# A change to a kernel

A Trainium2 kernel in raw Bass. Each change is traced through the code before it is run; then its result is given, and at the end why.

## The inputs

The reference program's inputs, by name, type and shape:

~~~text
x: float32 [4, 256, 256]
fside_BxS2xS2_0: float32 [4, 256, 256]
ctx_1024: float32 [4, 256, 128]
L0_attn_Wq: float32 [256, 256]
L0_attn_bq: float32 [256]
L0_attn_Wk: float32 [64, 256]
L0_attn_bk: float32 [64]
L0_attn_Wv: float32 [64, 256]
L0_attn_bv: float32 [64]
L0_attn_Wo: float32 [256, 256]
L0_attn_bo: float32 [256]
L0_attn_q_gain: float32 [16]
L0_ffn_w1: float32 [1024, 256]
L0_ffn_b1: float32 [1024]
L0_ffn_w2: float32 [256, 1024]
L0_ffn_b2: float32 [256]
L1_attn_Wq: float32 [256, 256]
L1_attn_Wkv_down: float32 [64, 256]
L1_attn_Wk_up: float32 [256, 64]
L1_attn_Wv_up: float32 [256, 64]
L1_attn_Wo: float32 [256, 256]
L1_xattn_Wq: float32 [128, 128]
L1_xattn_bq: float32 [128]
L1_xattn_Wk: float32 [128, 128]
L1_xattn_bk: float32 [128]
L1_ffn_gate_w: float32 [8, 256]
L1_ffn_w1: float32 [8, 352, 256]
L1_ffn_w2: float32 [8, 256, 176]
~~~

## The kernel

This version passes the check below. Parts that the changes do not touch are left out, as marked.

~~~python
import concourse.bass as bass
from concourse import mybir
from contextlib import ExitStack
def post_ln_decoder_two_layers(nc: bass.Bass, t: dict, out: bass.AP):
    F32 = mybir.dt.float32
    BF16 = mybir.dt.bfloat16
    F32R = mybir.dt.float32r
    I32 = mybir.dt.int32
    ALU = mybir.AluOpType
    ACT = mybir.ActivationFunctionType
    X = mybir.AxisListType.X
    P = 128
    B, S, D = t["x"].shape
    TT = B * S // P
    DC = D // P
    H, HD = 16, 16
# ... lines 17 to 27 left out
    CX = t["ctx_1024"].shape[2]
# ... lines 29 to 35 left out
    Q_EPS = 1e-6
    MAGIC = 12582912.0
    RSQRT_SEED = 0x5F3759DF
    with ExitStack() as ctx:
        def sb(name, shape, dt=F32):
            return ctx.enter_context(nc.sbuf_tensor(name, shape, dt))
        def sem(name):
            return ctx.enter_context(nc.semaphore(name))
        PS = ctx.enter_context(nc.psum_tensor("PS", [P, 8, 512], F32))
        def bank(i, cols=512, off=0, rows=P):
            return PS[0:rows, i, off:off + cols]
# ... lines 47 to 50 left out
        xT = sb("xT", [P, DC, B * S])
# ... lines 52 to 55 left out
        exponents = sb("exponents", [P, 2, B * DC])
# ... lines 57 to 77 left out
        ctxT = sb("ctxT", [P, B, S])
# ... lines 79 to 94 left out
        xmx = sb("xmx", [P, B, 2])
        xsm = sb("xsm", [P, B, 2])
        tsum = sb("tsum", [P, 2])
        tthr = sb("tthr", [P, 2, 2])
        amx = sb("amx", [P, 2, B * DC])
        qs = sb("qs", [P, 4, B * DC])
# ... lines 101 to 109 left out
        with nc.sbuf_tensor("arena", [P, ARENA], F32) as arena:
            pass
        arena_r = ctx.enter_context(nc.sbuf_tensor("arena_r", [P, ARENA], F32R))
        def carve(off, shape, dt=F32):
            n = 1
            for k in shape[1:]:
                n *= k
            words = n if dt == F32 else n // 2
            assert off + words <= ARENA, (off, shape)
            v = arena[0:shape[0], off:off + words]
            if dt != F32:
                v = v.bitcast(dt)
            names = "abcdef"[:len(shape) - 1]
            if len(shape) > 2:
                v = v.rearrange(f"p ({' '.join(names)}) -> p {' '.join(names)}",
                                **{names[i]: shape[i + 1] for i in range(len(shape) - 1)})
            return v
# ... lines 127 to 144 left out
        Qh = carve(0, [P, B, H, S], BF16)
        Kh = carve(8192, [P, B, H, S], BF16)
        qst = carve(16384, [P, 2, 2 * H * STK], BF16)
        kst = carve(19456, [P, 2, 2 * H * STK], BF16)
        Kh0 = carve(8192, [P, B, KV0, S], BF16)
        kst0 = carve(19456, [P, 2, 2 * KV0 * STK], BF16)
        res4 = [words_of(xb_words, 0, [P, 2, 2, D]), words_of(V1_words, 3072, [P, 2, 2, D])]
        rem = carve(22528, [P, 2, 2 * 2 * H * HD])
# ... lines 153 to 158 left out
        f_nat = carve(10240, [P, B, 2, D])
        c_nat = carve(12288, [P, B, 2, CX])
        w1n = carve(13312, [P, FCH, D])
        w1t = carve(15360, [P, FCH, D], BF16)
        w2n = carve(20224, [P, DC, FF])
        w2t = carve(13312, [P, DC, FF], BF16)
        tmpw = carve(24576, [P, 2048], BF16)
        absw = carve(1024, [P, 2048], BF16)
        wq1n = carve(16384, [P, DC, D])
        wo1n = carve(16896, [P, DC, D])
        wdn = carve(17408, [LAT, D])
        wkun = carve(17664, [P, 2, DC, LAT])
        xwn = carve(17920, [P, 2, CX])
        gwn = carve(18176, [E, D])
        m1n = carve(16384, [P, 2, EC, D])
        m2n = carve(22016, [P, DC, E * EI])
        mw1H = [carve_parts(0, [P, 2, EC * P]), carve_parts(2816, [P, 2, EC * P])]
        mw1L = [carve_parts(8192, [P, 2, EC * P]), carve_parts(11008, [P, 2, EC * P])]
        mw2H = carve_parts(16384, [P, EC, D])
        mw2L = carve_parts(19200, [P, EC, D])
        mw2f = words_of(PT_words, 0, [P, EC, D])
        fT = carve(19456, [P, B, DC, S])
        xqk = carve(0, [P, 2, B * S])
        xP = words_of(xb_words, 0, [P, B, 2, S])
        wq0n = carve(0, [P, DC + 1, D])
        wo0n = carve(24576, [P, DC, D])
        xw = carve(0, [P, B, 2, DC, S])
        q32 = carve(8192, [P, 2, 4, D])
        q16 = carve(10240, [P, 2, 4, D], BF16)
        qT = carve(11264, [P, B, 2, DC, S], BF16)
        wbc = carve(15360, [P, 2, D])
        hh = carve(15872, [P, 2, 2, D])
        sg = carve(16896, [P, 2, 2, D // 2])
        aa = carve(17408, [P, B, 2, D // 2])
        aT = carve(18432, [P, B, S])
        xw2 = carve(0, [P, B, 2, S])
# ... lines 195 to 197 left out
        h32 = carve(4096, [P, 2, 512])
# ... lines 199 to 209 left out
        w_loaded = {k: sem(f"{k}_loaded") for k in
                    ("ident", "const", "tables", "l0", "wo0", "f", "c", "w1", "w2", "l1", "xw", "gate", "m1", "m2")}
# ... lines 212 to 218 left out
        v_step = sem("v_step")
# ... lines 220 to 222 left out
        xT_ready = sem("xT_ready")
# ... lines 224 to 226 left out
        ratio_ready = sem("ratio_ready")
        root_ready = sem("root_ready")
        kept = sem("kept_by_causality")
        row_scales_ready = sem("row_scales_ready")
        sums_inverted = sem("context_sums_inverted")
# ... lines 232 to 242 left out
        A = [{k: sem(f"l{L}_{k}") for k in
              ("proj", "proj_read", "lat", "lat_ready", "v_ready", "hi", "rem", "mid", "lo", "squared", "stk_tr",
               "sq", "ev_act", "ev_dve", "smax", "mx", "mst", "mtr", "mT", "mrow", "sT", "pT", "av", "os", "ot2", "on",
               "otr", "OT")} for L in range(2)]
        Q = {k: sem(f"q_{k}") for k in
             ("xw", "nat", "q32", "q16", "qtr", "qT", "h", "wtr", "wbc", "hh", "sg", "aa", "atr", "aT",
              "xw2", "nat2", "q32b", "q16b", "qtr2", "qT2", "wtr2", "wbc2")}
        Fs = {k: sem(f"f_{k}") for k in ("up", "gelu", "parts", "down")}
        Xs = {k: sem(f"x_{k}") for k in ("proj", "qk", "en", "mx", "exp", "norm", "tr", "attT")}
        Ms = {k: sem(f"m_{k}") for k in ("logit", "lg", "exp", "comb", "ctr", "GB", "gu", "sg", "um", "am", "high", "parts")}
# ... lines 253 to 255 left out
        G = []
# ... lines 257 to 263 left out
        for b in range(0, B, 2):
            group([c_nat[:, b + k, r, :] for k in range(2) for r in range(2)],
                  ctxT[:, b:b + 2, :].rearrange("p a b -> p (a b)"), P, 512, False, "c")
        group([xwn[:, k, :] for k in range(2)], xwT[:, :, :].rearrange("p a b -> p (a b)"), P, 256, False, "xw")
# ... lines 268 to 281 left out
        for b in range(B):
            group([f_nat[:, b, r, dc * P:(dc + 1) * P] for dc in range(DC) for r in range(2)],
                  fT[:, b, :, :].rearrange("p a b -> p (a b)"), P, 512, False, "f")
        NGM = len(G)
# ... lines 286 to 305 left out
        def copied_out(eng, upto):
            for name, s_ in (("act", wt_act), ("dve", wt_dve)):
                n = sum(p[1] == name for p in PLAN[:upto])
                if n:
                    eng.wait_ge(s_, n)
# ... lines 311 to 344 left out
        def turned(stage, b):
            return XT_ORDER.index((stage, b)) + 1
# ... lines 347 to 358 left out
        def beside(L, step, g):
            lo, hi = (NG0, NGM) if L == 0 else (NGM, NG2)
# ... lines 361 to 372 left out
        def late_loads(sp):
            w = w_loaded
            sp.wait_ge(A[0]["stk_tr"], B * TG[0])
            sp.dma_start(xwn[:, 0, :], t["L1_xattn_Wq"]).then_inc(w["xw"], 16)
            sp.dma_start(xwn[:, 1, :], t["L1_xattn_Wk"]).then_inc(w["xw"], 16)
# ... lines 378 to 398 left out
        Q_SLOTS = {"hi": (0, 3, 1), "mid": (3, 5, 1), "lo": (5, 6, 1)}
        K_SLOTS = {"hi": (1, 6, 2), "mid": (2, 5, 2), "lo": (0, 1, 1)}
# ... lines 401 to 403 left out
        def stack(L, u, which, part):
# ... lines 405 to 411 left out
            lo, hi, st = (Q_SLOTS if which == "q" else K_SLOTS)[part]
# ... lines 413 to 457 left out
        def quant_transposes2(pe, b):
            if b == 0:
                pe.wait_ge(Xs["attT"], B)
# ... lines 461 to 468 left out
        def _(sp):
# ... lines 470 to 490 left out
            sp.wait_ge(A[1]["lo"], TT)
# ... lines 492 to 504 left out
        def _(pool):
            w = w_loaded
            count = {}
            def alone(ins, signal=p_step):
                count[signal.name] = count.get(signal.name, 0) + 1
                ins.then_inc(signal, 1)
                pool.wait_ge(signal, count[signal.name])
            alone(pool.memset(ones[:, :], 1.0), ones_set)
            alone(pool.memset(roundup[:, :], MAGIC), ones_set)
            alone(pool.memset(exponents[:, 0, :], -0.5))
            alone(pool.memset(exponents[:, 1, :], 0.5))
            alone(pool.memset(V1[:, :, :, HD:VW], 1.0), ones_set)
            alone(pool.memset(Kh0[MROW:MROW + 3, :, :, :].rearrange("p a b c -> p (a b c)"), -1.0), krow_set)
            def residual_bias(stage, bias):
                if stage == 2:
                    pool.wait_ge(Xs["tr"], B)
                for b in range(B):
# ... lines 522 to 526 left out
                        pool.wait_ge(x_normed, 4 * stage + b - 4 + 1)
                    for k in range(2):
                        alone(pool.tensor_tensor(xb[:, 2 * b + k, :], x[:, 2 * b + k, :], bias[:, :], ALU.add),
                              xb_ready if k else p_step)
            residual_bias(0, bo)
            def inverse_deviations(stage, b):
                n = normed(stage, b) // 2 + 1
# ... lines 534 to 543 stand in the diff
                                          ALU.is_lt)
            for n in range(B * NG):
                pool.wait_ge(A[0]["pT"], 3 * n + 2)
                diagonal = PT[:, n % 2, 0:1024].rearrange("p (h s) -> p h s", h=HG)[:, :, 0:P]
                pool.affine_select(diagonal, diagonal, pattern=[[0, HG], [1, P]], compare_op=ALU.is_ge, fill=0.0, base=0,
                                   channel_multiplier=-1).then_inc(kept, 1)
                pool.wait_ge(A[0]["pT"], 3 * n + 3)
                diagonal = PT[:, n % 2, 1024:1536].rearrange("p (h s) -> p h s", h=HG)
                pool.affine_select(diagonal, diagonal, pattern=[[0, HG], [1, P]], compare_op=ALU.is_ge, fill=0.0, base=0,
                                   channel_multiplier=-1).then_inc(kept, 1)
                if n < 2:
                    pool.wait_ge(thr_ready, 1)
                    alone(below(0, 1024 * n, 1024 * n + 1024), low_ready)
                elif 9 <= n < 11:
                    pool.wait_ge(thr_ready, 2)
                    pool.wait_ge(tern_ready, 1)
# ... lines 560 to 576 stand in the diff
            inverse_deviations(2, 0)
            inverse_deviations(2, 2)
            pool.wait_ge(x_normed, 12)
            alone(pool.memset(Kh[MROW:MROW + 3, :, :, :].rearrange("p a b c -> p (a b c)"), -1.0), krow_set)
            inverse_deviations(3, 0)
            inverse_deviations(4, 0)
            inverse_deviations(3, 2)
            for b in range(2):
                bs = slice(b * S, (b + 1) * S)
                pool.wait_ge(xT_ready, turned(5, b))
                alone(pool.tensor_tensor(xL[5][:, :, bs], xT[:, :, bs], xH[5][:, :, bs].bitcast(F32), ALU.subtract),
                      x_low0)
            for k in range(NG2, len(G)):
                pool.wait_ge(wt_act, PLAN[k][2])
                high, low, full = G[k][1]
                alone(pool.tensor_tensor(low, full, high.bitcast(F32), ALU.subtract), mw2_low)
# ... lines 593 to 596 left out
        def _(act):
# ... lines 598 to 606 left out
            def evac_xT(stage, lo=0, hi=B):
                for b in range(lo, hi):
                    act.wait_ge(xtr_done, turned(stage, b))
                    if stage in xH:
                        copy(xH[stage][:, :, b * S:(b + 1) * S], bank(xT_bank(stage, b)).rearrange("p (c s) -> p c s", c=DC))
                    copy(xT[:, :, b * S:(b + 1) * S], bank(xT_bank(stage, b)).rearrange("p (c s) -> p c s", c=DC))\
                        .then_inc(xT_ready, 1)
# ... lines 614 to 620 left out
            def attn_front(L):
# ... lines 622 to 647 left out
                for b in range(B):
# ... lines 649 to 654 left out
                    if b == 0:
                        evac_xT(3, 2, 4)
# ... lines 657 to 671 left out
            def hi_part(L, u):
# ... lines 673 to 677 left out
                for which in "qk":
                    dst = stack(L, u, which, "hi")
# ... lines 680 to 687 left out
                last.then_inc(a["hi"], 1)
# ... lines 689 to 698 left out
            def exponentials(L, n, j):
# ... lines 700 to 703 left out
                nc.scalar.activation(PT[:, n % 2, 512 * j:512 * (j + 1)], bank(3 + j), ACT.Exp, scale=NEG_SCALE)\
                    .then_inc(a["pT"], 1)
            def attn_back(L):
# ... lines 707 to 723 left out
                if L == 1:
                    evac_xT(4, 0, 2)
                copy_outputs(L, B * NG - 1)
                copy_OT(L, B - 1)
                if L == 0:
                    evac_xT(1, 0, 2)
            evac_groups(act, copy, 0, NG0 - 1, "act")
            evac_xT(0)
            attn_front(0)
            attn_back(0)
            for n in range(2):
                for k in range(2):
                    act.wait_ge(bias_loaded, 16 * 4)
# ... lines 737 to 747 stand in the diff
            def integers(b):
                act.wait_ge(row_scales_ready, b + 1)
                if b >= 2:
                    act.wait_ge(Q["q16"], b - 1)
                k = 2 * (b % 2)
                for i in range(4):
                    ins = nc.scalar.activation(q32[:, b % 2, i, :], PS[:, k + i // 2, (i % 2) * D:(i % 2 + 1) * D], ACT.Identity,
                                               bias=roundup[:, 0:1], scale=rrq[:, b, i:i + 1])
                ins.then_inc(Q["q32"], 1)
            def copy_qT(b):
                act.wait_ge(Q["qtr"], b + 1)
                copy(qT[:, b].rearrange("p a b c -> p (a b c)"), bank16(4 + b % 2)).then_inc(Q["qT"], 1)
            def copy_row_scales(b):
                act.wait_ge(Q["wtr"], b + 1)
                if b >= 2:
                    act.wait_ge(Q["hh"], b - 1)
                copy(wbc[:, b % 2, :], bank(b % 2, D)).then_inc(Q["wbc"], 1)
            def silu(b):
                act.wait_ge(Q["hh"], b + 1)
# ... lines 767 to 786 stand in the diff
                act.wait_ge(Q["atr"], b + 1)
                copy(aT[:, b, :], bank(2 + b % 2, S)).then_inc(Q["aT"], 1)
            for b in range(B):
                act.wait_ge(Xs["tr"], b + 1)
                copy(attT[:, b, :, :].rearrange("p a b -> p (a b)"), bank(4 + b % 2)).then_inc(Xs["attT"], 1)
            def integers2(b):
                act.wait_ge(Q["q32b"], b + 1)
                nc.scalar.activation(q16[:, b % 2, :, 0:CX], q32[:, b % 2, :, 0:CX], ACT.Copy, bias=-MAGIC)\
# ... lines 795 to 798 left out
            def copy_row_scales2(b):
# ... lines 800 to 802 left out
                copy(wbc[:, b % 2, :], bank(b % 2, D)).then_inc(Q["wbc2"], 1)
# ... lines 804 to 810 left out
            evac_xT(2, 0, 1)
            integers2(3)
            evac_xT(2, 1, 2)
# ... lines 814 to 817 left out
            for n in range(2 * FCH):
                if n == AT_XT + 1:
                    evac_xT(2, 2, 4)
# ... lines 821 to 829 left out
            evac_xT(3, 0, 2)
# ... lines 831 to 833 left out
            evac_xT(5, 0, 2)
            def router_exp(pair):
                act.wait_ge(Ms["lg"], pair + 1)
                tl = slice(4 * pair, 4 * pair + 4)
                nc.scalar.activation(gp[:, tl, :], gl[:, tl, :], ACT.Exp).then_inc(Ms["exp"], 1)
# ... lines 839 to 844 left out
            for n in range(2 * EC):
# ... lines 846 to 849 left out
                if n == 1:
                    evac_xT(4, 2, 4)
# ... lines 852 to 854 left out
                if n == AT_LOGITS - 1:
                    evac_xT(5, 2, 4)
# ... lines 857 to 859 left out
        def _(dve):
            v = nc.vector
            steps = [0]
            def link(ins):
                steps[0] += 1
                ins.then_inc(v_step, 1)
                dve.wait_ge(v_step, steps[0])
            def rsqrt(y, a, tmp):
                link(v.tensor_scalar(y.bitcast(I32), a.bitcast(I32), 1, None, ALU.logical_shift_right))
                link(v.tensor_scalar(y.bitcast(I32), y.bitcast(I32), -1.0, float(RSQRT_SEED), ALU.mult, ALU.add))
                for _ in range(3):
                    link(v.tensor_tensor(tmp, y, y, ALU.mult))
                    link(v.scalar_tensor_tensor(tmp, tmp, -0.5, a, ALU.mult, ALU.mult))
                    link(v.scalar_tensor_tensor(y, tmp, 1.5, y, ALU.add, ALU.mult))
# ... lines 874 to 881 left out
            def tile_stats(stage, b):
# ... lines 883 to 887 left out
                for i in range(2):
                    ins = v.bn_stats(stat[:, 2 * (b % 2) + i, :], r[:, b % 2, i, :])
                if b % 2:
                    link(ins)
            def norm_stats(stage, b):
                if (stage, b) != (5, 2):
                    tile_stats(stage, b)
                    tile_stats(stage, b + 1)
                for i in range(4):
                    ins = v.bn_aggr(mv[:, i, :], stat[:, i, :])
                ins.then_inc(variances, 1)
            def norm_apply(stage, b):
                r = sums_of(stage, b)
                dve.wait_ge(rstd_ready, normed(stage, b) // 2 + 1)
                for i in range(4):
                    ins = v.tensor_scalar(x[:, 2 * b + i, :], r[:, i // 2, i % 2, :], mv[:, i, 0:1], rstd[:, i:i + 1],
                                          ALU.subtract, ALU.mult)
                    if i % 2:
                        ins.then_inc(x_normed, 1)
            def norm_pair(stage, b):
                norm_stats(stage, b)
                norm_apply(stage, b)
            def rem_part(L, u):
                a = A[L]
                if u >= 2:
                    dve.wait_ge(a["lo"], u - 1)
                dve.wait_ge(a["hi"], u + 1)
                for which in "qk":
                    hi = stack(L, u, which, "hi")[:, :, 0, :]
                    src = part_source(L, u, which)
                    dst = remainder(L, u, which)
                    if L == 0:
                        nh = H if which == "q" else KVH[0]
                        for half in range(2):
                            ins = v.tensor_tensor(dst[:, half * nh:(half + 1) * nh], src[:, half],
                                                  hi[:, half * nh:(half + 1) * nh], ALU.subtract)
                    else:
                        ins = v.tensor_tensor(dst, src, hi, ALU.subtract)
                ins.then_inc(a["rem"], 1)
            def lo_part(L, u):
                a = A[L]
                dve.wait_ge(a["mid"], u + 1)
                for which in "qk":
                    mid = stack(L, u, which, "mid")[:, :, 0, :]
                    ins = v.tensor_tensor(stack(L, u, which, "lo")[:, :, 0, :], remainder(L, u, which), mid, ALU.subtract)
                ins.then_inc(a["lo"], 1)
# ... lines 934 to 940 left out
            def thresholds():
                for k in range(2):
# ... lines 943 to 945 left out
                    v.tensor_scalar(tthr[:, k, 1:2], tthr[:, k, 0:1], -1.0, None, ALU.mult).then_inc(thr_ready, 1)
# ... lines 947 to 963 left out
            def normed_queries_and_keys(b0):
# ... lines 965 to 968 left out
                link(v.tensor_reduce(qss[:, :], sq.rearrange("p (h d) -> p h d", d=HD), X, ALU.add))
                link(v.tensor_scalar(qss[:, :], qss[:, :], 1.0 / HD, RMS_EPS, ALU.mult, ALU.add))
                rsqrt(qrs[:, :], qss[:, :], qnt[:, :])
                rq = qrs[:, :].rearrange("p (t h) -> p t h", t=4)[:, :, 0:H]
                link(v.tensor_tensor(rq, rq, gain[:, :].unsqueeze(1).to_broadcast([P, 4, H]), ALU.mult))
                q3 = q2.rearrange("p (h d) -> p h d", d=HD)
                link(v.tensor_tensor(q3, q3, qrs[:, :].unsqueeze(2).to_broadcast([P, 4 * HEADS0, HD]), ALU.mult))
            def rotate(b):
                a = A[0]
                if b >= 2:
                    dve.wait_ge(a["lo"], b - 1)
                hf = HD // 2
                for k in range(2):
# ... lines 982 to 985 left out
                    v.tensor_tensor(ri, qi, cos, ALU.mult)
                    v.tensor_tensor(si[:, :, 0:hf], qi[:, :, hf:HD], s1, ALU.mult)
                    ins = v.tensor_tensor(si[:, :, hf:HD], qi[:, :, 0:hf], s2, ALU.mult)
                link(ins)
# ... lines 990 to 1025 left out
            def row_maxima(L, b, g, m, between):
# ... lines 1027 to 1029 left out
                v.tensor_reduce(mx[:, b % 2, 0, HG * g:HG * g + HG],
                                bank(set_).rearrange("p (h s) -> p h s", h=HG), X, ALU.max).then_inc(a["mx"], 1)
# ... lines 1032 to 1034 left out
                v.tensor_reduce(mx[:, b % 2, 1, HG * g:HG * g + HG],
                                PS[:, set_ + 1:set_ + 3, :].rearrange("p a (h s) -> p (a h) s", h=2), X, ALU.max)\
                    .then_inc(a["mx"], 1)
            def divide_outputs(L, j):
# ... lines 1039 to 1042 left out
                link(v.reciprocal(rsum[:, j % 2], o[:, :, :, HD]))
                if b >= 2 and g == 0:
                    dve.wait_ge(a["otr"], b - 1)
                v.tensor_tensor(on[:, b % 2, :, HG * HD * g:HG * HD * (g + 1)]
                                .rearrange("p t (h d) -> p t h d", h=HG), o[:, :, :, 0:HD],
                                rsum[:, j % 2].unsqueeze(3).to_broadcast([P, 2, HG, HD]),
                                ALU.mult).then_inc(a["on"], 1)
            def channel_maxima(b):
                dve.wait_ge(xT_ready, turned(1, b))
# ... lines 1052 to 1057 stand in the diff
            def attention_residual(L, b):
                dve.wait_ge(y_ready, 4 * 2 * L + b + 1)
                if L == 0:
                    dve.wait_ge(xb_ready, b + 1)
                add_residual(3 * L, b, bank(7).rearrange("p (t d) -> p t d", t=2), xb if L == 0 else x)
            def evac_parts(lo, hi):
                for k in range(lo, hi):
# ... lines 1065 to 1069 left out
            def low_x(stage, lo, hi):
                for b in range(lo, hi):
                    bs = slice(b * S, (b + 1) * S)
                    dve.wait_ge(xT_ready, turned(stage, b))
                    v.tensor_tensor(xL[stage][:, :, bs], xT[:, :, bs], xH[stage][:, :, bs].bitcast(F32),
                                    ALU.subtract).then_inc(x_low, 1)
            def attn_back(L):
                a = A[L]
                for step in range(STEPS):
                    for g in range(NG):
# ... lines 1080 to 1101 left out
                            divide_outputs(L, n - 1)
                        if L == 0 and step == B and g in (0, 3):
                            ternary(g // 3)
                        if g == 2 and step == LAG + 2:
                            norm_stats(3 * L, 0)
                        elif g == 0 and step == LAG + 3:
# ... lines 1108 to 1140 stand in the diff
                ins = v.reciprocal(rrq[:, b, :], rsc[:, b, :])
                if ready is v_step:
                    link(ins)
                else:
                    ins.then_inc(ready, 1)
            def whole_numbers(b):
                dve.wait_ge(Q["q32"], b + 1)
# ... lines 1148 to 1175 stand in the diff
                    dve.wait_ge(Q["aa"], b - 1)
                for i in range(2):
# ... lines 1178 to 1186 stand in the diff
            def round2(b):
                dve.wait_ge(Q["nat2"], b + 1)
                nat = bank(b).rearrange("p (t d) -> p t d", t=4)
                row_scales(b, nat)
                if b >= 2:
                    dve.wait_ge(Q["q16b"], b - 1)
                for i in range(4):
                    ins = v.tensor_scalar(q32[:, b % 2, i, 0:CX], nat[:, i, :], rrq[:, b, i:i + 1], MAGIC, ALU.mult, ALU.add)
                ins.then_inc(Q["q32b"], 1)
            def quantised_residual(b):
                dve.wait_ge(y_ready, 4 * 1 + b + 1)
                dve.wait_ge(Q["wbc2"], b + 1)
                for i in range(2):
                    ins = v.scalar_tensor_tensor(y2[:, b % 2, i, :], bank(6 + b if b < 2 else b, D, i * D), rsc[:, b, i:i + 1],
                                                 wbc[:, b % 2, :], ALU.mult, ALU.mult)
                ins.then_inc(y_done, 1)
# ... lines 1203 to 1209 left out
            norm_pair(1, 0)
# ... lines 1211 to 1213 left out
            for n in range(2 * FCH + 1):
# ... lines 1215 to 1220 left out
                elif n == 1:
                    norm_stats(1, 2)
                elif n == 3:
                    norm_apply(1, 2)
                elif n == AT_XT + 1:
                    low_x(2, 2, 4)
                elif n == FCH + 2:
                    norm_stats(2, 0)
                elif n == FCH + 4:
                    norm_apply(2, 0)
# ... lines 1231 to 1236 left out
            norm_pair(2, 2)
            attn_front(1)
            attn_back(1)
            def router(pair, parts=(0, 1, 2)):
# ... lines 1241 to 1250 left out
                if 0 in parts:
                    dve.wait_ge(Ms["logit"], pair + 1)
                    lg = bank(4 + 2 * pair, 4 * E).rearrange("p (t e) -> p t e", e=E)
                    link(v.tensor_reduce(largest, lg, X, ALU.max))
                    v.tensor_tensor(gl_, lg, bc(largest), ALU.subtract).then_inc(Ms["lg"], 1)
                    dve.wait_ge(Ms["exp"], pair + 1)
                    link(v.tensor_reduce(total, gp_, X, ALU.add))
                    link(v.reciprocal(total, total))
                    link(v.tensor_tensor(gp_, gp_, bc(total), ALU.mult))
                for j, cur in enumerate((gp_, gq_)):
                    if j in parts:
                        link(v.tensor_reduce(tops[j], cur, X, ALU.max))
                        link(v.tensor_tensor(gr_, cur, bc(tops[j]), ALU.is_equal))
                        link(v.tensor_tensor(gr_, gr_, ordb, ALU.mult))
                        link(v.tensor_reduce(first, gr_, X, ALU.max))
                        link(v.tensor_tensor(picked[j], gr_, bc(first), ALU.is_equal))
                        if j == 0:
                            link(v.scalar_tensor_tensor(flat(gq_), flat(picked[0]), -2.0, flat(gp_), ALU.mult, ALU.add))
                if 2 in parts:
                    link(v.tensor_tensor(picked[0], picked[0], picked[1], ALU.add))
                    link(v.tensor_tensor(both, tops[0], tops[1], ALU.add))
                    link(v.reciprocal(both, both))
                    link(v.tensor_tensor(picked[0], picked[0], gp_, ALU.mult))
                    link(v.tensor_tensor(gq_, picked[0], bc(both), ALU.mult))
# ... lines 1275 to 1279 left out
            def gated(n):
                blk = n // EC
                dve.wait_ge(Ms["gu"], n + 1)
                dve.wait_ge(Ms["GB"], blk + 1)
                if n >= 2:
                    dve.wait_ge(Ms["parts"], n - 1)
                v.tensor_tensor(um[:, n % 2, :], bank(2 * (n % 2) + 1), GB[:, blk * 512:(blk + 1) * 512],
                                ALU.mult).then_inc(Ms["um"], 1)
                dve.wait_ge(Ms["um"], n + 1)
                dve.wait_ge(Ms["sg"], n + 1)
                v.tensor_tensor(am[:, n % 2, :], sgm[:, n % 2, :], um[:, n % 2, :], ALU.mult).then_inc(Ms["am"], 1)
# ... lines 1291 to 1333 left out
        def _(pe):
            mm = nc.tensor.matmul
            def transpose_x(stage, lo=0, hi=B):
                for b in range(lo, hi):
                    if stage == 0:
                        pe.wait_ge(x_rest_loaded if b else x_loaded, 16)
                    else:
                        pe.wait_ge(x_normed, normed(stage - 1, b))
                    if stage == 2 and b < 2:
                        pe.wait_ge(y_done, b + 1)
                    elif stage == 3 and b < 2:
                        pe.wait_ge(xT_ready, turned(2, b + 2))
                    elif stage == 4 and b < 2:
                        copied_out(pe, NG2)
                    elif stage == 4:
                        pe.wait_ge(xT_ready, turned(5, b - 2))
                    elif stage == 5 and b < 2:
                        pe.wait_ge(out_read, 16)
                    elif stage == 5:
                        pe.wait_ge(context_read, b + 1)
                    elif b >= 2:
                        pe.wait_ge(xT_ready, turned(stage, b - 2))
                    for c in range(DC):
                        for k in range(2):
                            last = nc.tensor.transpose(bank(xT_bank(stage, b), P, c * S + k * P),
                                                       x[:, 2 * b + k, c * P:(c + 1) * P], ident[:, :])
                    last.then_inc(xtr_done, 1)
            def context(b):
                pe.wait_ge(xT_ready, turned(4, b))
                if b >= 2:
                    pe.wait_ge(xT_ready, turned(4, 3))
# ... lines 1365 to 1370 left out
            def project(L):
                a = A[L]
                def latents(n):
                    pe.wait_ge(xT_ready, turned(3, 2 * n + 1))
# ... lines 1375 to 1381 left out
                def project_tile(tt):
                    b = tt // 2
                    ts = slice(tt * P, (tt + 1) * P)
                    if L == 0:
                        pe.wait_ge(xT_ready, b + 1)
# ... lines 1387 to 1426 left out
            def stack_transposes(L, b, lo=0, hi=None):
                a = A[L]
                pe.wait_ge(a["lo"], b + 1 if L == 0 else 2 * b + 2)
                for g, (srcs, dst) in list(enumerate(tr_groups(L, b)))[lo:hi]:
                    n = b * TG[L] + g
                    if n == 0:
                        pe.wait_ge(xT_ready, 12 * L + B)
# ... lines 1434 to 1441 left out
            def attn_back(L):
# ... lines 1443 to 1513 left out
                def values(j):
# ... lines 1515 to 1520 left out
                    elif j == LAG * NG:
                        pe.wait_ge(a["mx"], 2 * B * NG)
                    elif j >= 1:
# ... lines 1524 to 1527 left out
                    for i in range(HG):
                        mm(PS[VW * i:VW * (i + 1), ob, 0:S], V1[:, 2 * b, kv(HG * g + i), :], p0[:, i, :],
                           start=True, stop=False)
                    for i in range(HG):
                        last = mm(PS[VW * i:VW * (i + 1), ob, P:S], V1[:, 2 * b + 1, kv(HG * g + i), :], p1[:, i, :],
# ... lines 1533 to 1539 left out
                def transpose_maxima(b):
# ... lines 1541 to 1543 left out
                    elif b >= 1:
# ... lines 1545 to 1549 left out
                def transpose_outputs(b):
# ... lines 1551 to 1553 left out
                    elif b >= 1:
# ... lines 1555 to 1559 left out
                def project_outputs(b):
                    pe.wait_ge(a["OT"], b + 1)
                    for k in range(2):
                        for c in range(DC):
                            last = mm(bank(7, D, k * D), OT[:, b % 2, c, k * P:(k + 1) * P], woT[L][:, c, :],
                                      start=(c == 0), stop=(c == DC - 1))
                    last.then_inc(y_ready, 1)
                for step in range(STEPS):
                    for g in range(NG):
# ... lines 1569 to 1577 left out
                        lo, hi = beside(L, step, g)
                        if hi > lo and step == B and g == 0:
                            pe.wait_ge(a["mx"], 2 * B * NG)
                        pe_groups(pe, lo, hi)
# ... lines 1582 to 1589 left out
                if L == 1:
                    transpose_x(4, 0, 2)
                    pe.wait_ge(Xs["attT"], B)
# ... lines 1593 to 1605 left out
            copied_out(pe, NG0 - 1)
# ... lines 1607 to 1609 left out
            copied_out(pe, NG0)
            attn_back(0)
            copied_out(pe, NG0 + 3)
            for n in range(2):
                for k in range(2):
                    if n >= 1:
                        pe.wait_ge(Xs["qk"], 2 * n + k - 1)
                    mm(bank(4 + k), xwT[:, k, :], ctxT[:, 2 * n:2 * n + 2, :].rearrange("p a b -> p (a b)"),
                       start=True, stop=True).then_inc(Xs["proj"], 1)
# ... lines 1619 to 1636 stand in the diff
                            last = nc.tensor.transpose(bank(2 * (b % 2) + w_, P, k * D + c * P),
                                                       xw[:, b, w_, c, k * P:(k + 1) * P], ident[:, :])
                last.then_inc(Q["nat"], 1)
            def products(b):
# ... lines 1641 to 1669 stand in the diff
            for b in range(B):
                pe.wait_ge(Q["aa"], b + 1)
                if b >= 2:
                    pe.wait_ge(Q["aT"], b - 1)
                else:
                    pe.wait_ge(Q["q32"], B)
# ... lines 1676 to 1678 left out
            for b in range(B):
                pe.wait_ge(Xs["norm"], b + 1)
                if b >= 2:
                    pe.wait_ge(Xs["attT"], b - 1)
                for j in range(2):
                    for k in range(2):
                        last = nc.tensor.transpose(bank(4 + b % 2, P, j * S + k * P),
                                                   xP[:, b, k, j * P:(j + 1) * P], ident[:, :])
                last.then_inc(Xs["tr"], 1)
# ... lines 1688 to 1693 left out
            def products2(b):
# ... lines 1695 to 1697 left out
                elif b >= 2:
                    pe.wait_ge(Q["q32b"], b + 1)
                for k in range(2):
                    last = mm(bank(6 + b if b < 2 else b, D, k * D), qT[:, b, 0, 0, k * P:(k + 1) * P], qT[:, b, 1, 0, :],
# ... lines 1702 to 1716 left out
            def ffn_up(n):
# ... lines 1718 to 1724 left out
                for i, part in enumerate((xH[2], xL[2])):
                    for c in range(DC):
                        last = mm(bank(n % 2), w1T[:, c, f * P:(f + 1) * P], part[:, c, blk * 512:(blk + 1) * 512],
                                  start=(i == 0 and c == 0), stop=(i == 1 and c == DC - 1))
                last.then_inc(Fs["up"], 1)
            def ffn_down(n):
# ... lines 1731 to 1734 left out
                for k in range(4):
                    for i in range(2):
                        last = mm(bank(2 + 2 * blk + k // 2, D, (k % 2) * D), hP[:, n % 3, i, k * P:(k + 1) * P],
# ... lines 1738 to 1753 left out
            def logits(pair):
                pe.wait_ge(xT_ready, turned(5, 2 * pair + 1))
                for i in range(4):
                    tt = 4 * pair + i
                    for c in range(DC):
                        last = mm(bank(4 + 2 * pair, E, i * E), xT[:, c, tt * P:(tt + 1) * P], gwT[:, c, :],
# ... lines 1760 to 1767 left out
            def up(n):
# ... lines 1769 to 1771 left out
                elif n == 1:
                    copied_out(pe, len(G))
# ... lines 1774 to 1776 left out
                pe.wait_ge(xT_ready, turned(5, 2 * blk + 1))
# ... lines 1778 to 1868 left out
~~~

## The check

Each version is built for the chip and then run in the instruction-level simulator with its race detector on. The run must end, and the outputs must be finite and agree with the reference within bounds. A version can fail by a data race, a semaphore race, a deadlock, NaN or inf, wrong values, a read of memory that it has not written, or a refusal by the build. The simulator fills memory that was never written with NaN and refuses most reads of bytes that still belong to an earlier tile.

## Change 1, to the kernel above

~~~diff
--- before.py
+++ after.py
@@ -534,10 +534,10 @@
                 pool.wait_ge(variances, n)
                 alone(pool.tensor_scalar(va[:, :], mv[:, :, 1], LN_EPS, None, ALU.add))
                 alone(pool.tensor_tensor(rstd[:, :], va[:, :], exponents[:, 0, 0:4], ALU.pow), rstd_ready)
-            def smooth_roots(linear, n):
+            def smooth_roots(linear, lo, hi):
                 pool.wait_ge(ratio_ready, linear)
-                alone(pool.tensor_tensor(qs[:, 2, 0:n], qs[:, 0, 0:n], exponents[:, 1, 0:n], ALU.pow))
-                alone(pool.tensor_scalar(qs[:, 1, 0:n], qs[:, 2, 0:n], Q_EPS, None, ALU.max), root_ready)
+                alone(pool.tensor_tensor(qs[:, 2, lo:hi], qs[:, 0, lo:hi], exponents[:, 1, lo:hi], ALU.pow))
+                alone(pool.tensor_scalar(qs[:, 1, lo:hi], qs[:, 2, lo:hi], Q_EPS, None, ALU.max), root_ready)
             def below(k, lo, hi):
                 wn = (w1n, w2n)[k]
                 return pool.tensor_scalar(tmpw[:, lo:hi], wn.rearrange("p a b -> p (a b)")[:, lo:hi], tthr[:, k, 1:2], None,
@@ -560,17 +560,26 @@
                     alone(below(1, 1024 * (n - 9), 1024 * (n - 8)), low_ready)
                 elif n == 11:
                     inverse_deviations(0, 0)
+            smooth_roots(1, 0, 2 * DC)
             inverse_deviations(0, 2)
-            smooth_roots(1, B * DC)
-            pool.wait_ge(sums_inverted, 1)
-            for b in range(B):
+            smooth_roots(2, 2 * DC, B * DC)
+            def scaled_weights(b):
                 for k in range(2):
                     ins = pool.tensor_scalar(xP[:, b, k, :], xP[:, b, k, :], xsm[:, b, k:k + 1], None, ALU.mult)
                 ins.then_inc(Xs["norm"], 1)
-            for b in range(B):
+            def gated(b):
                 pool.wait_ge(Q["sg"], b + 1)
                 alone(pool.tensor_tensor(aa[:, b], sg[:, b % 2], hh[:, b % 2, :, D // 2:D], ALU.mult), Q["aa"])
-            smooth_roots(2, B)
+            pool.wait_ge(sums_inverted, 1)
+            scaled_weights(0)
+            gated(0)
+            scaled_weights(1)
+            gated(1)
+            scaled_weights(2)
+            gated(2)
+            gated(3)
+            scaled_weights(3)
+            smooth_roots(3, 0, B)
             inverse_deviations(1, 0)
             inverse_deviations(1, 2)
             residual_bias(2, b2)
@@ -737,11 +746,10 @@
                     act.wait_ge(Xs["proj"], 2 * n + k + 1)
                     nc.scalar.activation(xqk[:, k, n * 512:(n + 1) * 512], bank(4 + k), ACT.Identity,
                                          bias=xbias[:, k:k + 1]).then_inc(Xs["qk"], 1)
-            evac_xT(1, 2, 4)
-            for b in range(B):
+            def context_exponentials(b):
                 act.wait_ge(Xs["mx"], b + 1)
                 for k in range(2):
-                    last = nc.scalar.activation(xP[:, b, k, :], bank(b, S, k * S), ACT.Exp,
+                    last = nc.scalar.activation(xP[:, b, k, :], bank(4 + b, S, k * S), ACT.Exp,
                                                 bias=xmx[:, b, k:k + 1], accum_out=xsm[:, b, k:k + 1])
                 last.then_inc(Xs["exp"], 1)
             act.wait_ge(ones_set, 2)
@@ -767,20 +775,25 @@
                 if b >= 2:
                     act.wait_ge(Q["aa"], b - 1)
                 nc.scalar.activation(sg[:, b % 2], hh[:, b % 2, :, 0:D // 2], ACT.Silu).then_inc(Q["sg"], 1)
+            context_exponentials(0)
+            evac_xT(1, 2, 4)
             integers(0)
+            context_exponentials(1)
             integers(1)
+            copy_row_scales(0)
             copy_qT(0)
+            copy_row_scales(1)
+            context_exponentials(2)
+            copy_qT(1)
+            context_exponentials(3)
             integers(2)
-            copy_qT(1)
+            silu(0)
             integers(3)
-            copy_row_scales(0)
-            copy_row_scales(1)
+            silu(1)
+            copy_row_scales(2)
             copy_qT(2)
+            copy_row_scales(3)
             copy_qT(3)
-            silu(0)
-            copy_row_scales(2)
-            silu(1)
-            copy_row_scales(3)
             silu(2)
             silu(3)
             for b in range(B):
@@ -1052,6 +1065,22 @@
                 ins = v.tensor_reduce(amx[:, 0, b * DC:(b + 1) * DC], xT[:, :, b * S:(b + 1) * S], X, ALU.max,
                                       apply_absolute_value=True)
                 return ins
+            def weight_maxima(b):
+                v.tensor_reduce(amx[:, 1, b * DC:(b + 2) * DC], fT[:, b:b + 2, :, :].rearrange("p b c s -> p (b c) s"), X,
+                                ALU.max, apply_absolute_value=True)
+            def smooth_ratios(lo, hi):
+                link(v.tensor_scalar(amx[:, :, lo:hi], amx[:, :, lo:hi], Q_EPS, None, ALU.max))
+                link(v.reciprocal(qs[:, 0, lo:hi], amx[:, 1, lo:hi]))
+                v.tensor_tensor(qs[:, 0, lo:hi], amx[:, 0, lo:hi], qs[:, 0, lo:hi], ALU.mult).then_inc(ratio_ready, 1)
+            def smooth_scales(linear, lo, hi):
+                dve.wait_ge(root_ready, linear)
+                link(v.reciprocal(qs[:, 0, lo:hi], qs[:, 1, lo:hi]))
+            def scaled_operands(b):
+                for c in range(DC):
+                    j = b * DC + c
+                    v.tensor_scalar(xw[:, b, 0, c, :], xT[:, c, b * S:(b + 1) * S], qs[:, 0, j:j + 1], None, ALU.mult)
+                    ins = v.tensor_scalar(xw[:, b, 1, c, :], fT[:, b, c, :], qs[:, 1, j:j + 1], None, ALU.mult)
+                ins.then_inc(Q["xw"], 1)
             def context_residual(b):
                 dve.wait_ge(context_ready, b + 1)
                 add_residual(4, b, bank(b if b < 2 else 4 + b).rearrange("p (t d) -> p t d", t=2), x)
@@ -1108,33 +1137,33 @@
                             norm_apply(3 * L, 0)
                 if L == 1:
                     context_residual(0)
+                if L == 0:
+                    copied_out(dve, NGM)
+                    weight_maxima(0)
                 divide_outputs(L, B * NG - 1)
                 if L == 1:
                     context_residual(1)
                     norm_pair(4, 0)
                 if L == 0:
-                    copied_out(dve, NGM)
-                    v.tensor_reduce(amx[:, 1, :], fT[:, :, :, :].rearrange("p b c s -> p (b c) s"), X, ALU.max,
-                                    apply_absolute_value=True)
+                    weight_maxima(2)
                     channel_maxima(0)
-                    channel_maxima(1)
+                    link(channel_maxima(1))
+                    smooth_ratios(0, 2 * DC)
                 attention_residual(L, B - 1)
                 if L == 0:
-                    norm_pair(0, 2)
+                    norm_stats(0, 2)
+                    smooth_scales(1, 0, 2 * DC)
+                    scaled_operands(0)
+                    scaled_operands(1)
+                    norm_apply(0, 2)
             evac_groups(dve, v.tensor_copy, 0, NG0 - 1, "dve")
             dve.wait_ge(ones_set, 3)
             attn_front(0)
             attn_back(0)
-            for b in range(B):
+            def context_maxima(b):
                 dve.wait_ge(Xs["en"], b + 1)
-                v.tensor_reduce(xmx[:, b, :], bank(b).rearrange("p (t s) -> p t s", t=2), X, ALU.max,
+                v.tensor_reduce(xmx[:, b, :], bank(4 + b).rearrange("p (t s) -> p t s", t=2), X, ALU.max,
                                 negate=True).then_inc(Xs["mx"], 1)
-            def smooth_scales(linear, n):
-                link(v.tensor_scalar(amx[:, :, 0:n], amx[:, :, 0:n], Q_EPS, None, ALU.max))
-                link(v.reciprocal(qs[:, 0, 0:n], amx[:, 1, 0:n]))
-                v.tensor_tensor(qs[:, 0, 0:n], amx[:, 0, 0:n], qs[:, 0, 0:n], ALU.mult).then_inc(ratio_ready, 1)
-                dve.wait_ge(root_ready, linear)
-                link(v.reciprocal(qs[:, 0, 0:n], qs[:, 1, 0:n]))
             def row_scales(b, nat, ready=v_step):
                 link(v.tensor_reduce(rsc[:, b, :], nat, X, ALU.max, apply_absolute_value=True))
                 link(v.tensor_scalar(rsc[:, b, :], rsc[:, b, :], Q_EPS, 1.0 / 127.0, ALU.max, ALU.mult))
@@ -1148,28 +1177,11 @@
                 if b >= 2:
                     dve.wait_ge(Q["qtr"], b - 1)
                 v.tensor_scalar(q16[:, b % 2], q32[:, b % 2], -MAGIC, None, ALU.add).then_inc(Q["q16"], 1)
-            channel_maxima(2)
-            link(channel_maxima(3))
-            smooth_scales(1, B * DC)
-            for b in range(B):
-                for c in range(DC):
-                    j = b * DC + c
-                    v.tensor_scalar(xw[:, b, 0, c, :], xT[:, c, b * S:(b + 1) * S], qs[:, 0, j:j + 1], None, ALU.mult)
-                    ins = v.tensor_scalar(xw[:, b, 1, c, :], fT[:, b, c, :], qs[:, 1, j:j + 1], None, ALU.mult)
-                ins.then_inc(Q["xw"], 1)
-            for b in range(B):
+            def row_scales1(b):
                 dve.wait_ge(Q["nat"], b + 1)
                 k = 2 * (b % 2)
-                nat = PS[:, k:k + 2, :].rearrange("p a (t d) -> p (a t) d", t=2)
-                row_scales(b, nat, row_scales_ready)
-                if b == 0:
-                    dve.wait_ge(Xs["exp"], B)
-                    v.reciprocal(xsm[:, :, :], xsm[:, :, :]).then_inc(sums_inverted, 1)
-                    v.tensor_reduce(amx[:, 1, 0:B], ctxT[:, :, :], X, ALU.max, apply_absolute_value=True)
-                else:
-                    whole_numbers(b - 1)
-            whole_numbers(B - 1)
-            for b in range(B):
+                row_scales(b, PS[:, k:k + 2, :].rearrange("p a (t d) -> p (a t) d", t=2), row_scales_ready)
+            def scaled_product(b):
                 dve.wait_ge(Q["h"], b + 1)
                 dve.wait_ge(Q["wbc"], b + 1)
                 if b >= 2:
@@ -1178,9 +1190,35 @@
                     ins = v.scalar_tensor_tensor(hh[:, b % 2, i, :], bank(6 + b % 2, D, i * D), rsc[:, b, i:i + 1],
                                                  wbc[:, b % 2, :], ALU.mult, ALU.mult)
                 ins.then_inc(Q["hh"], 1)
+            context_maxima(0)
+            row_scales1(0)
+            context_maxima(1)
+            row_scales1(1)
+            channel_maxima(2)
+            link(channel_maxima(3))
+            smooth_ratios(2 * DC, B * DC)
+            context_maxima(2)
+            whole_numbers(0)
+            context_maxima(3)
+            whole_numbers(1)
+            smooth_scales(2, 2 * DC, B * DC)
+            scaled_operands(2)
+            scaled_operands(3)
+            dve.wait_ge(Xs["exp"], B)
+            v.reciprocal(xsm[:, :, :], xsm[:, :, :]).then_inc(sums_inverted, 1)
+            v.tensor_reduce(amx[:, 1, 0:B], ctxT[:, :, :], X, ALU.max, apply_absolute_value=True)
+            row_scales1(2)
+            scaled_product(0)
+            row_scales1(3)
+            scaled_product(1)
+            whole_numbers(2)
+            whole_numbers(3)
+            scaled_product(2)
+            scaled_product(3)
             dve.wait_ge(Q["aT"], B)
             link(v.tensor_reduce(amx[:, 0, 0:B], aT, X, ALU.max, apply_absolute_value=True))
-            smooth_scales(2, B)
+            smooth_ratios(0, B)
+            smooth_scales(3, 0, B)
             for b in range(B):
                 v.tensor_scalar(xw2[:, b, 0, :], aT[:, b, :], qs[:, 0, b:b + 1], None, ALU.mult)
                 v.tensor_scalar(xw2[:, b, 1, :], ctxT[:, b, :], qs[:, 1, b:b + 1], None, ALU.mult).then_inc(Q["xw2"], 1)
@@ -1619,18 +1657,19 @@
             pe.wait_ge(Xs["qk"], 4)
             copied_out(pe, NGM)
             pe.wait_ge(xT_ready, turned(1, 1))
-            for b in range(B):
+            def energies(b):
+                if b >= 2:
+                    pe.wait_ge(xT_ready, turned(1, b))
                 for k in range(2):
-                    last = mm(bank(b, S, k * S), xqk[:, 0, b * S + k * P:b * S + (k + 1) * P],
+                    last = mm(bank(4 + b, S, k * S), xqk[:, 0, b * S + k * P:b * S + (k + 1) * P],
                               xqk[:, 1, b * S:(b + 1) * S], start=True, stop=True)
                 last.then_inc(Xs["en"], 1)
-            transpose_x(1, 2, 4)
             def scaled_to_rows(b):
                 pe.wait_ge(Q["xw"], b + 1)
-                if b < 2:
-                    pe.wait_ge(Xs["exp"], 2 * b + 2)
-                if b >= 2:
-                    pe.wait_ge(Q["q32"], b - 1)
+                if b == 2:
+                    pe.wait_ge(Q["wbc"], 2)
+                elif b == 3:
+                    pe.wait_ge(Q["q32"], 2)
                 for w_ in range(2):
                     for k in range(2):
                         for c in range(DC):
@@ -1641,29 +1680,37 @@
                 pe.wait_ge(Q["qT"], b + 1)
                 if b >= 2:
                     pe.wait_ge(Q["hh"], b - 1)
-                elif b == 0:
-                    pe.wait_ge(xT_ready, 8)
+                else:
+                    pe.wait_ge(Xs["exp"], b + 3)
                 for k in range(2):
                     for c in range(DC):
                         last = mm(bank(6 + b % 2, D, k * D), qT[:, b, 0, c, k * P:(k + 1) * P], qT[:, b, 1, c, :],
                                   start=(c == 0), stop=(c == DC - 1))
                 last.then_inc(Q["h"], 1)
-                if b >= 2:
-                    pe.wait_ge(Q["wbc"], b - 1)
-                else:
-                    pe.wait_ge(Q["q32"], 3)
+            def spread_row_scales(b):
+                pe.wait_ge(Q["q32"], 3 if b >= 2 else 1)
+                pe.wait_ge(row_scales_ready, b + 1)
                 for k in range(2):
                     last = nc.tensor.transpose(bank(b % 2, P, k * P), rsc[:, b, 2 + k:3 + k].to_broadcast([P, P]), ident[:, :])
                 last.then_inc(Q["wtr"], 1)
             scaled_to_rows(0)
+            energies(0)
+            energies(1)
             scaled_to_rows(1)
-            scaled_to_rows(2)
+            transpose_x(1, 2, 4)
+            energies(2)
+            energies(3)
+            spread_row_scales(0)
             quant_transposes(pe, 0)
-            scaled_to_rows(3)
+            spread_row_scales(1)
             quant_transposes(pe, 1)
             products(0)
+            scaled_to_rows(2)
             products(1)
+            scaled_to_rows(3)
+            spread_row_scales(2)
             quant_transposes(pe, 2)
+            spread_row_scales(3)
             quant_transposes(pe, 3)
             products(2)
             products(3)
~~~

### Trace

1. Hunks, in the diff's order.
- Pool: `smooth_roots` takes a range `lo:hi`; it touches `qs`, `exponents`, `ratio_ready` and `root_ready`.
- Pool: the roots are split into three calls, and `scaled_weights` and `gated` are interleaved (`xP`, `xsm`, `aa`, `Xs["norm"]`, `Q["aa"]`).
- ACT: `context_exponentials(b)` reads bank `4 + b` instead of `b`, and `evac_xT(1, 2, 4)` moves.
- ACT: the quantised-product calls are reordered.
- DVE: `weight_maxima`, `smooth_ratios`, `smooth_scales` and `scaled_operands` are defined early (`amx`, `fT`, `qs`, `xw`, `Q["xw"]`).
- DVE: the end of `attn_back(0)` now holds the first ratios, the first scales and `scaled_operands(0)` and `(1)`. `context_maxima` reads bank `4 + b`.
- DVE: `row_scales1` and `scaled_product` become functions, and the main sequence is interleaved.
- PE: `energies(b)` writes bank `4 + b`. The waits of `scaled_to_rows` and `products` change, `spread_row_scales` is split off, and the order is new.

2. Sizes. `evac_xT` splits a 512-column bank as `"p (c s)"` with `c=DC`, and `transpose_x` places two blocks of P at `c * S + k * P`. That gives S = 256 and DC = 2, so D = 256. `context_residual` uses `b if b < 2 else 4 + b` within eight banks, which fits B = 4. As a check, `f_nat = carve(10240, [P, B, 2, D])` takes 2048 words and ends at 12288, where `c_nat` begins.

3. Pool counts. `smooth_roots(1, 0, 4)` waits `ratio_ready` 1, `(2, 4, 8)` waits 2 and `(3, 0, 4)` waits 3. DVE increments in `smooth_ratios(0, 4)`, `(4, 8)` and `(0, 4)`, in that order. `root_ready` rises to 1, 2, 3, against `smooth_scales(1)`, `(2)` and `(3)`. `exponents` has B*DC = 8 columns, so the slice `4:8` is inside it. The counts agree.

4. Could the early Pool call block the deviations? Pool waits `ratio_ready` 1 before `inverse_deviations(0, 2)`. DVE issues `smooth_ratios(0, 2 * DC)` before `norm_stats(0, 2)`, and its `wait_ge(root_ready, 1)` comes after that. Pool serves the root first and the deviations second, then DVE reaches `norm_apply(0, 2)`. No cycle here.

5. PSUM. The projections use banks 4 and 5, and PE waits `Xs["qk"]` 4 before any energies. `scaled_to_rows(0)` writes banks 0 and 1, and `(1)` writes 2 and 3; the energies write 4 to 7. `products(0)` writes bank 6 after `Xs["exp"]` 3, and `products(1)` writes bank 7 after `Xs["exp"]` 4, so `context_exponentials(2)` and `(3)` have read them. `spread_row_scales(0)` and `(1)` write banks 0 and 1 after `Q["q32"]` 1, which `integers(0)` posts once it has read both. `scaled_to_rows(2)` waits `Q["wbc"]` 2, so those row scales have left the banks. `scaled_to_rows(3)` waits `Q["q32"]` 2 for banks 2 and 3. The printed lines close these. `xT_bank` is left out, so the banks of `transpose_x(1, 2, 4)` stay unchecked; `energies(2)` and `(3)` do wait `turned(1, b)`.

6. Now the arena addresses behind the early `scaled_operands`. `xw = carve(0, [P, B, 2, DC, S])` is fp32 with 4*2*2*256 = 4096 words, from 0 to 4095. Batch 0 occupies words 0 to 1023 and batch 1 words 1024 to 2047. What else lives at those words at that time?
- `Qh = carve(0, ...)` holds 8192 words of layer-0 queries. DVE writes `xw` only after `attention_residual(0, 3)`, whose `wait_ge(y_ready, 4)` follows the last output projection on PE. Matmuls complete in program order by the Trainium skill's TensorE page, so the score matmuls have finished. This closes.
- `xqk = carve(0, [P, 2, B * S])` is 2*1024 = 2048 words, from 0 to 2047. It is the same storage as `xw` of batches 0 and 1.

7. Who writes `xqk`, and when? ACT does, after `attn_back(0)`: `nc.scalar.activation(xqk[:, k, n * 512:(n + 1) * 512], bank(4 + k), ...)`, each write behind `act.wait_ge(Xs["proj"], 2 * n + k + 1)`.
- n = 0, k = 0: words 0 to 511.
- n = 0, k = 1: words 1024 to 1535.
- n = 1, k = 0: words 512 to 1023.
- n = 1, k = 1: words 1536 to 2047.

DVE's first `scaled_operands(0)` writes go to words 0 to 255 and 512 to 767 (c = 0), then 256 to 511 and 768 to 1023. Batch 1 repeats this at 1024 to 2047.

8. Does anything order the two writers? Before `scaled_operands(0)`, DVE waits `xT_ready` for `turned(1, 1)`, `y_ready` 4 and `root_ready` 1. The evacuation behind the first comes before the `xqk` loop on ACT, so it does not cover the loop. The second comes from PE before the projections. The third comes from Pool, whose prior waits are `kept`-side counts and `ratio_ready` 1. None depends on `Xs["qk"]`.

In the other direction ACT waits `bias_loaded` and `Xs["proj"]`. PE issues the projections after `attn_back(0)` with `copied_out(pe, NG0 + 3)` and `Xs["qk"]` waits. The first DVE signals after an `xw` write are `Q["xw"]` and, later, `x_normed` from `norm_apply(0, 2)`. PE waits `Q["xw"]` only in `scaled_to_rows(0)`, after the projections, and batch 2 and 3's `x_normed` only in `transpose_x(1, 2, 4)`, later still. So the DVE and ACT writes of words 0 to 2047 are unordered both ways.

9. Was that ordering present before? The removed DVE loop `for b in range(B): dve.wait_ge(Xs["en"], b + 1)` ran ahead of every `xw` write. `Xs["en"]` 4 meant that PE had finished reading `xqk`. The new placement of batches 0 and 1 drops exactly that wait. Batches 2 and 3 use words 2048 to 4095, outside `xqk`, and also follow `context_maxima(3)`.

10. Could the values survive some schedule? PE waits `Xs["qk"]` 4 and `Q["xw"]` 1, then reads `xw[:, 0]` in `scaled_to_rows(0)`, then reads `xqk` in `energies(0)`. If ACT wrote last, batch 0's rows are context projections. If DVE wrote last, the energies use scaled activations. Both tensors are needed from one storage, and `xw[:, 1]` may even be written while energies read. No schedule is right.

11. Would a hang come first? `energies(2)` waits `turned(1, 2)`, and ACT evacuates it after `context_exponentials(0)`, which needs only `energies(0)`. `integers(0)` needs `row_scales1(0)`, which needs `scaled_to_rows(0)`. `products(0)` needs exponentials 2, which follow `copy_row_scales(1)` and so `spread_row_scales(1)`, already issued. `silu(0)` needs `scaled_product(0)`, after `row_scales1(2)` and `scaled_to_rows(2)`, whose `Q["wbc"]` 2 is earlier on ACT. Pool's `gated(0)` needs `Q["sg"]` 1, and its `scaled_weights(1)` does not feed that silu. No cycle appears, and the conflicting writes lie ahead of all of this.

12. Weighing. The certain fault is the shared storage of `xw[:, 0:2]` and `xqk`, with DVE and ACT writing it and no semaphore path between them. Wrong values would follow on any schedule, but the race detector meets the unordered writes first. The forecast is a data race in SBUF.

Verdict before the run: it fails with a data race (chance of passing: 3 in 100).

### Result

The version failed with a data race.

~~~text
RaceCondition: Single-core race (core 0)
WRITE(arena) without proper synchronization with prior op WRITE(arena) which is Activation instruction #132, but this WRITE is only synchronized with Activation instructions through #131.
Prior Instruction I-674 : ACT Activation wait:S[x_proj]>=1 out=[dt.float32@arena_set:[[25600, 128], [1, 512]]] in=[dt.float32@PS_set+2048:[[4096, 128], [1, 512]], dt.float32@xbias_set:[[2, 128], [1, 1]], 1, 0] func=ActivationFunctionType.Identity  update:S[x_qk]++1
Current Instruction I-1746 : DVE TensorScalarPtr wait:S[v_step]>=72 out=[dt.float32@arena_set:[[25600, 128], [1, 256]]] in=[dt.float32@xT_set:[[2048, 128], [1, 256]], dt.float32@qs_set:[[32, 128], [1, 1]]] op0=AluOpType.mult reverse0=False op1=AluOpType.bypass reverse1=False apply_transpose=False is_tensor_scalar_addr=False is_scalar_tensor_tensor=False is_tensor_tensor_scan=False negate_second_output=False 
~~~

## Trying a fix

Steps 6 to 9 found it. ACT instruction I-674, the `xqk` write waiting `x_proj` 1, and DVE I-1746, a 256-word `xw` write in `arena_set`, share words 0 to 2047. The repair must give both values separate storage; delaying `scaled_operands` until the energies would undo the early placement.

~~~diff
--- before.py
+++ after.py
@@ -179,5 +179,5 @@
         mw2f = words_of(PT_words, 0, [P, EC, D])
         fT = carve(19456, [P, B, DC, S])
-        xqk = carve(0, [P, 2, B * S])
+        xqk = carve(4096, [P, 2, B * S])
         xP = words_of(xb_words, 0, [P, B, 2, S])
         wq0n = carve(0, [P, DC + 1, D])
~~~

`xw` keeps words 0 to 4095 and `xqk` takes 4096 to 6143, inside the 25600 words. The old queries there were last read by score matmuls, which `Xs["proj"]` puts before the ACT writes. `h32` also starts at 4096 but likely serves only the later feed-forward part, as do the left-out carves. The remaining risk is an unprinted user of these words, or a second fault in the reordered waits that the race hid; the traced bank and semaphore counts close. Chance of passing: 85 in 100.

The patched version passed the check.

The pass confirms that words 4096 to 6143 are free for `xqk` while it is in use, in the simulator only, as the patched version was not run on a chip. The patch cures the fault by giving each value its own storage; it adds no wait and gives up nothing of the early `scaled_operands`. The forecast guessed at left-out lines for `h32` and the unprinted carves; the run shows no clash there, but not what they hold. The text before the patch gives the two reported instructions too wide an overlap: I-674 writes words 0 to 511 and I-1746 words 0 to 255, so these two share words 0 to 255. It is the buffers, `xqk` and `xw` of batches 0 and 1, that share words 0 to 2047.

## Why change 1 failed

The deciding rule, that writes by two engines to the same bytes need proper synchronization between them, comes from the message. Before the change, the `dve.wait_ge(Xs["en"], b + 1)` loop protected these words: its count of 4 meant that PE had read all of `xqk` before any `xw` write.

A chip would be harmed: energies and scaled rows need both contents, and either order of the writes destroys one. Not run on a chip.

The trace in hindsight. The forecast of the trace was right. Step 7, with the missing path in step 8 and the dropped wait in step 9, decided it.

Two side remarks are inexact. Step 11 says that `context_exponentials(0)` "needs only `energies(0)`"; it waits for `Xs["mx"]` 1, which DVE posts in `context_maxima(0)`, after `norm_apply(0, 2)` and its wait for Pool's `rstd_ready`. By step 4 those waits close, so no cycle follows. Step 8 says Pool's "prior waits are `kept`-side counts and `ratio_ready` 1". Pool increments `kept` and does not wait on it in the printed lines; its printed waits include `A[0]["pT"]`, `thr_ready`, `tern_ready` and `variances`. None is `Xs["qk"]`, so the conclusion stands.

Step 5 left `xT_bank` open because it is not printed. The patched version keeps the same banks, waits and order, so its pass settles, for the simulator, that doubt and the search for a cycle in step 11.

To carry over. When a producer is moved ahead of a wait loop in a kernel that carves buffers from one arena, work out the word range it writes and check every buffer carved at those words for a reader or writer that the passed-over wait had ordered.
